# A change to a kernel

A Trainium2 kernel in Tile. Each change is traced through the code before it is run; then its result is given, and at the end why.

## The inputs

The reference program's inputs, by name, type and shape:

~~~text
x: float32 [8, 256, 128]
ctx_1024: float32 [8, 1601, 128]
mask_BxS2_bf0: bool [8, 1601]
g_xattn: float32 [1]
g_ffn: float32 [1]
L0_xattn_Wq: float32 [128, 1024]
L0_xattn_bq: float32 [1024]
L0_xattn_Wk: float32 [128, 1024]
L0_xattn_bk: float32 [1024]
L0_xattn_Wv: float32 [128, 1024]
L0_xattn_bv: float32 [1024]
L0_xattn_Wo: float32 [1024, 128]
L0_xattn_bo: float32 [128]
L0_ffn_W1: float32 [8, 128, 512]
L0_ffn_b1: float32 [8, 512]
L0_ffn_W2: float32 [8, 512, 128]
L0_ffn_b2: float32 [8, 128]
L0_ffn_Wr: float32 [128, 8]
L0_ffn_br: float32 [8]
~~~

## The kernel

This version passes the check below.

~~~python
from contextlib import ExitStack
import concourse.bass as bass
import concourse.tile as tile
from concourse import mybir
from concourse.masks import make_identity
from concourse._compat import with_exitstack
F32 = mybir.dt.float32
BF16 = mybir.dt.bfloat16
U8 = mybir.dt.uint8
AF = mybir.ActivationFunctionType
ALU = mybir.AluOpType
AX = mybir.AxisListType
PSUM = bass.MemoryType.PSUM
P = 128
B, S, D = 8, 256, 128
SK = 1601
H, DK = 16, 64
E, FF = 8, 512
NPAIR = B // 2
NC = H // 2
NHC = FF // P
EPS = 1e-5
NEG = -1e30
NEG_ALL = -1e29
U0, K0, K1, U1, SW = 1, 2, 130, 386, 387
@with_exitstack
def tile_gated_xattn_moe(
    ctx: ExitStack,
    tc: tile.TileContext,
    x, cx, mask, g_x, g_f, wq, bq, wk, bk, wv, bv, wo, bo, w1, b1, w2, b2, wr, br, out,
):
    nc = tc.nc
    const = ctx.enter_context(tc.tile_pool(name="const", bufs=1))
    p1 = ctx.enter_context(tc.tile_pool(name="p1", bufs=1))
    p2 = ctx.enter_context(tc.tile_pool(name="p2", bufs=2))
    p3 = ctx.enter_context(tc.tile_pool(name="p3", bufs=3))
    p4 = ctx.enter_context(tc.tile_pool(name="p4", bufs=4))
    ps_s = ctx.enter_context(tc.tile_pool(name="ps_s", bufs=2, space=PSUM))
    ps_t = ctx.enter_context(tc.tile_pool(name="ps_t", bufs=2, space=PSUM))
    ps_o = ctx.enter_context(tc.tile_pool(name="ps_o", bufs=1, space=PSUM))
    ps_f = ctx.enter_context(tc.tile_pool(name="ps_f", bufs=1, space=PSUM))
    ps_m = ctx.enter_context(tc.tile_pool(name="ps_m", bufs=2, space=PSUM))
    def misc(name):
        return ps_m.tile([P, 512], F32, tag="misc", name=name)
    x_sb = [const.tile([P, 4, D], F32, name=f"x_{p}") for p in range(NPAIR)]
    c_sb = [const.tile([P, 4, D], F32, name=f"c_{p}") for p in range(NPAIR)]
    def load_x(eng, p):
        eng.dma_start(
            out=x_sb[p].rearrange("p (b t) d -> p b t d", b=2),
            in_=x[2 * p : 2 * p + 2].rearrange("b (t p) d -> p b t d", p=P),
        )
    def load_c(eng, p):
        for b in range(2):
            eng.dma_start(
                out=c_sb[p][:, 2 * b : 2 * b + 2], in_=cx[2 * p + b, 0:S, :].rearrange("(t p) d -> p t d", p=P)
            )
    wq_sb = const.tile([P, H * DK], F32, name="wq_sb")
    wk_sb = const.tile([P, H * DK], F32, name="wk_sb")
    wv_sb = const.tile([P, H * DK], F32, name="wv_sb")
    wo_sb = const.tile([P, NC, D], F32, name="wo_sb")
    w1_sb = const.tile([P, E, FF], F32, name="w1_sb")
    w2_sb = const.tile([P, E, NHC, D], F32, name="w2_sb")
    wr_sb = const.tile([P, E], F32, name="wr_sb")
    bo_sb = const.tile([1, D], F32, name="bo_sb")
    br_sb = const.tile([P, E], F32, name="br_sb")
    g_sb = const.tile([P, 2], F32, name="g_sb")
    mask_sb = const.tile([P, B, S], U8, name="mask_sb")
    NB = 3 * NC + E * NHC + E
    brow = const.tile([NB, P], F32, name="brow")
    load_x(nc.sync, 0)
    load_c(nc.scalar, 0)
    nc.gpsimd.dma_start(out=mask_sb, in_=mask[:, 0:S].partition_broadcast(P))
    for i, b_ in enumerate((bq, bk, bv)):
        nc.scalar.dma_start(out=brow[i * NC : (i + 1) * NC, :], in_=b_.rearrange("(c p) -> c p", p=P))
    nc.scalar.dma_start(out=brow[24:56, :], in_=b1.rearrange("e (c p) -> (e c) p", p=P))
    nc.scalar.dma_start(out=brow[56:64, :], in_=b2)
    nc.sync.dma_start(out=wq_sb, in_=wq)
    nc.sync.dma_start(out=wk_sb, in_=wk)
    nc.sync.dma_start(out=wv_sb, in_=wv)
    nc.scalar.dma_start(out=g_sb[:, 0:1], in_=g_x.partition_broadcast(P))
    nc.scalar.dma_start(out=g_sb[:, 1:2], in_=g_f.partition_broadcast(P))
    nc.scalar.dma_start(out=br_sb, in_=br.partition_broadcast(P))
    nc.scalar.dma_start(out=bo_sb, in_=bo.rearrange("(o d) -> o d", o=1))
    nc.scalar.dma_start(out=wr_sb, in_=wr)
    nc.sync.dma_start(out=wo_sb, in_=wo.rearrange("(c p) d -> p c d", p=P))
    load_x(nc.sync, 1)
    load_c(nc.sync, 1)
    nc.sync.dma_start(out=w1_sb, in_=w1.rearrange("e d f -> d e f"))
    nc.sync.dma_start(
        out=w2_sb.rearrange("p e c d -> p (e c) d"), in_=w2.rearrange("e (c p) d -> p (e c) d", p=P)
    )
    for p in range(2, NPAIR):
        load_x(nc.sync, p)
        load_c(nc.sync, p)
    ident = const.tile([P, P], F32, name="ident")
    make_identity(nc, ident)
    ident_bf = const.tile([P, P], BF16, name="ident_bf")
    nc.vector.tensor_copy(ident_bf, ident)
    ones = const.tile([P, P], F32, name="ones")
    nc.vector.memset(ones, 1.0)
    mhalf = const.tile([P, 4], F32, name="mhalf")
    nc.vector.memset(mhalf, -0.5)
    sel = const.tile([E, E, P], F32, name="sel")
    nc.vector.tensor_copy(sel, ident[0:E, 0:E].unsqueeze(2).to_broadcast([E, E, P]))
    sel_bf = const.tile([E, E, P], BF16, name="sel_bf")
    nc.vector.tensor_copy(sel_bf, sel)
    rank = const.tile([P, E], F32, name="rank")
    for e in range(E):
        nc.vector.memset(rank[:, e : e + 1], float(E - e))
    causal = const.tile([P, SW], F32, name="causal")
    nc.gpsimd.memset(causal, 0.0)
    for at in (K0, K1 + P):
        nc.gpsimd.affine_select(
            out=causal[:, at : at + P],
            in_=causal[:, at : at + P],
            compare_op=ALU.is_ge,
            fill=NEG,
            base=0,
            pattern=[[-1, P]],
            channel_multiplier=1,
        )
    bias = const.tile([P, B, SW], BF16, name="bias")
    nc.vector.memset(bias[:, :, 0:1], 0.0)
    nc.vector.memset(bias[:, :, U0 : U0 + 1], NEG_ALL)
    nc.vector.memset(bias[:, :, U1 : U1 + 1], NEG_ALL)
    for at, n in ((K0, P), (K1, S)):
        nc.vector.scalar_tensor_tensor(
            out=bias[:, :, at : at + n],
            in0=mask_sb[:, :, 0:n],
            scalar=NEG,
            in1=causal[:, at : at + n].unsqueeze(1).to_broadcast([P, B, n]),
            op0=ALU.mult,
            op1=ALU.add,
        )
    tg = const.tile([P, 2], F32, name="tg")
    nc.scalar.activation(tg, g_sb, AF.Tanh)
    bt_ps = misc("bt_ps")
    nc.tensor.transpose(bt_ps[:, 0:NB], brow, ident[0:NB, 0:NB])
    bT = const.tile([P, NB], F32, name="bT")
    nc.vector.tensor_copy(bT, bt_ps[:, 0:NB])
    bqT = const.tile([P, NC], F32, name="bqT")
    nc.vector.tensor_scalar(bqT, bT[:, 0:NC], 0.125, None, ALU.mult)
    b2s = const.tile([P, 1], F32, name="b2s")
    nc.vector.tensor_reduce(b2s, bT[:, 56:64], AX.X, ALU.add)
    csum = const.tile([P, B, D], F32, name="csum")
    NR = (SK - S) // P
    TAIL = SK - S - NR * P
    def context_sum(b):
        rest = p2.tile([P, NR, D], F32, tag="rest", name=f"rest_{b}")
        nc.gpsimd.dma_start(out=rest, in_=cx[b, S : S + NR * P, :].rearrange("(p c) d -> p c d", c=NR))
        tail = p2.tile([TAIL, D], F32, tag="tail", name=f"tail_{b}")
        nc.gpsimd.dma_start(out=tail, in_=cx[b, S + NR * P : SK, :])
        add = nc.gpsimd.tensor_tensor
        add(rest[:, 0:5], rest[:, 0:5], rest[:, 5:10], ALU.add)
        add(rest[:, 0:2], rest[:, 0:2], rest[:, 2:4], ALU.add)
        cc = c_sb[b // 2][:, 2 * (b % 2) : 2 * (b % 2) + 2, :]
        add(rest[:, 0:2], rest[:, 0:2], cc, ALU.add)
        add(rest[:, 0], rest[:, 0], rest[:, 1], ALU.add)
        add(csum[:, b], rest[:, 0], rest[:, 4], ALU.add)
        add(csum[0:TAIL, b], csum[0:TAIL, b], tail, ALU.add)
    z0 = const.tile([B, D], F32, name="z0")
    def mean_value():
        cm_ps = misc("cm_ps")
        for b in range(B):
            nc.tensor.matmul(cm_ps[:, b : b + 1], lhsT=csum[:, b], rhs=ones[:, 0:1], start=True, stop=True)
        cm = const.tile([P, B], F32, name="cm")
        nc.vector.tensor_scalar(cm, cm_ps[:, 0:B], 1.0 / SK, None, ALU.mult)
        vm_ps = misc("vm_ps")
        for c in range(NC):
            nc.tensor.matmul(
                vm_ps[:, c * B : (c + 1) * B], lhsT=wv_sb[:, c * P : (c + 1) * P], rhs=cm, start=True, stop=True
            )
        vm = const.tile([P, NC, B], F32, name="vm")
        nc.vector.tensor_copy(vm.rearrange("p c b -> p (c b)"), vm_ps[:, 0 : NC * B])
        z_ps = misc("z_ps")
        for c in range(NC):
            nc.tensor.matmul(z_ps[0:B, 0:D], lhsT=vm[:, c], rhs=wo_sb[:, c], start=(c == 0), stop=(c == NC - 1))
        nc.vector.tensor_copy(z0, z_ps[0:B, 0:D])
    def layernorm(dst, src, name):
        st = p2.tile([P, 4, 6], F32, tag="ln_st", name=f"st_{name}")
        mv = p2.tile([P, 4, 2], F32, tag="ln_mv", name=f"mv_{name}")
        for t in range(4):
            nc.vector.bn_stats(st[:, t], src[:, t])
            nc.vector.bn_aggr(mv[:, t], st[:, t])
        ve = p2.tile([P, 4], F32, tag="ln_ve", name=f"ve_{name}")
        nc.vector.tensor_scalar(ve, mv[:, :, 1], EPS, None, ALU.add)
        rstd = p2.tile([P, 4], F32, tag="ln_rs", name=f"rs_{name}")
        nc.gpsimd.tensor_tensor(rstd, ve, mhalf, ALU.pow)
        for t in range(4):
            nc.vector.tensor_scalar(
                dst[:, t], src[:, t], mv[:, t, 0:1], rstd[:, t : t + 1], ALU.subtract, ALU.mult
            )
    def transposed(dst, src, name):
        ps = misc(f"tr_{name}")
        for t in range(4):
            nc.tensor.transpose(ps[:, t * P : (t + 1) * P], src[:, t], ident)
        nc.vector.tensor_copy(dst, ps)
    xT, cT, qT, kT, vS, attT, umask = {}, {}, {}, {}, {}, {}, {}
    def prologue(p):
        cT[p] = p2.tile([P, 512], F32, tag="cT", name=f"cT_{p}")
        transposed(cT[p], c_sb[p], f"c{p}")
        xn = p1.tile([P, 4, D], F32, tag="xn", name=f"xn_{p}")
        layernorm(xn, x_sb[p], f"x{p}")
        xT[p] = p2.tile([P, 512], F32, tag="xT", name=f"xT_{p}")
        transposed(xT[p], xn, f"x{p}")
    def project(p, c):
        cols = slice(c * P, (c + 1) * P)
        q_ps = misc(f"q_{p}_{c}")
        nc.tensor.matmul(q_ps, lhsT=wq_sb[:, cols], rhs=xT[p], start=True, stop=True)
        qT[p, c] = p3.tile([P, 512], F32, tag="qT", name=f"qT_{p}_{c}")
        nc.scalar.activation(qT[p, c], q_ps, AF.Identity, bias=bqT[:, c : c + 1], scale=0.125)
        k_ps = misc(f"k_{p}_{c}")
        nc.tensor.matmul(k_ps, lhsT=wk_sb[:, cols], rhs=cT[p], start=True, stop=True)
        kT[p, c] = p3.tile([P, 512], F32, tag="kT", name=f"kT_{p}_{c}")
        nc.scalar.activation(kT[p, c], k_ps, AF.Identity, bias=bT[:, NC + c : NC + c + 1])
        if c % 4 == 0:
            v = p2.tile([P, 4, 512], F32, tag="v", name=f"v_{p}_{c // 4}")
            for t in range(4):
                v_ps = misc(f"v_{p}_{c}_{t}")
                nc.tensor.matmul(
                    v_ps, lhsT=cT[p][:, t * P : (t + 1) * P], rhs=wv_sb[:, c * P : c * P + 512], start=True, stop=True
                )
                nc.vector.tensor_copy(v[:, t], v_ps)
            vS[p, c // 4] = v
    def where(s):
        return s // 32, (s % 32) // 4, (s % 4) // 2, s % 2
    prob, probT, out_ps = {}, {}, {}
    def scores(s):
        p, c, b, j = where(s)
        rows = slice(DK * j, DK * (j + 1))
        q, k = qT[p, c], kT[p, c]
        sc = ps_s.tile([P, 512], F32, tag="sc", name=f"sc_{s}")
        nc.tensor.matmul(sc[:, 0:SW], lhsT=ident_bf, rhs=bias[:, 2 * p + b], start=True, stop=False)
        nc.tensor.matmul(
            sc[:, K0 : K0 + P],
            lhsT=q[rows, b * S : b * S + P],
            rhs=k[rows, b * S : b * S + P],
            start=False,
            stop=False,
        )
        nc.tensor.matmul(
            sc[:, K1 : K1 + S],
            lhsT=q[rows, b * S + P : (b + 1) * S],
            rhs=k[rows, b * S : (b + 1) * S],
            start=False,
            stop=True,
        )
        nmax = p4.tile([P, 2], F32, tag="nmax", name=f"nmax_{s}")
        ssum = p4.tile([P, 2], F32, tag="ssum", name=f"ssum_{s}")
        pr = p4.tile([P, SW], F32, tag="prob", name=f"prob_{s}")
        for t, (lo, hi) in enumerate(((U0, K1), (K1, SW))):
            nc.vector.tensor_reduce(nmax[:, t : t + 1], sc[:, lo:hi], AX.X, ALU.max, negate=True)
            nc.scalar.activation(
                pr[:, lo:hi], sc[:, lo:hi], AF.Exp, bias=nmax[:, t : t + 1], accum_out=ssum[:, t : t + 1]
            )
        if c == 0 and j == 0:
            if b == 0:
                umask[p] = p2.tile([P, 4], F32, tag="um", name=f"um_{p}")
            nc.gpsimd.tensor_copy(umask[p][:, 2 * b : 2 * b + 1], pr[:, U0 : U0 + 1])
            nc.gpsimd.tensor_copy(umask[p][:, 2 * b + 1 : 2 * b + 2], pr[:, U1 : U1 + 1])
        rs = p4.tile([P, 2], F32, tag="rs", name=f"rs_{s}")
        nc.vector.reciprocal(rs, ssum)
        nc.vector.tensor_scalar(pr[:, K0:K1], pr[:, K0:K1], rs[:, 0:1], None, ALU.mult)
        nc.vector.tensor_scalar(pr[:, K1:U1], pr[:, K1:U1], rs[:, 1:2], None, ALU.mult)
        prob[s] = pr
    def turn(s):
        pr = prob.pop(s)
        ps = ps_t.tile([P, 512], F32, tag="pt", name=f"pt_{s}")
        for i in range(3):
            nc.tensor.transpose(ps[:, i * P : (i + 1) * P], pr[:, K0 + i * P : K0 + (i + 1) * P], ident)
        pt = p3.tile([P, 3 * P], F32, tag="probT", name=f"probT_{s}")
        nc.vector.tensor_copy(pt, ps[:, 0 : 3 * P])
        probT[s] = pt
    def values(s):
        p, c, b, j = where(s)
        if s % 4 == 0:
            out_ps[p, c] = ps_o.tile([P, 2, S], F32, tag="o", name=f"o_{p}_{c}")
        o = out_ps[p, c][DK * j : DK * (j + 1), b]
        pt, v = probT.pop(s), vS[p, c // 4]
        cols = slice((c % 4) * P + DK * j, (c % 4) * P + DK * (j + 1))
        nc.tensor.matmul(o, lhsT=v[:, 2 * b, cols], rhs=pt[:, 0:S], start=True, stop=False)
        nc.tensor.matmul(o[:, P:S], lhsT=v[:, 2 * b + 1, cols], rhs=pt[:, S : S + P], start=False, stop=True)
        if s % 4 == 3:
            attT[p, c] = p1.tile([P, 512], F32, tag="attT", name=f"attT_{p}_{c}", bufs=NC + 2)
            nc.vector.tensor_scalar(
                attT[p, c],
                out_ps.pop((p, c)).rearrange("p b s -> p (b s)"),
                bT[:, 2 * NC + c : 2 * NC + c + 1],
                None,
                ALU.add,
            )
    x1, x2T, route, xm, hid, acc = {}, {}, {}, {}, {}, {}
    def attention_out(p):
        zb_ps = misc(f"zb_{p}")
        for b in range(2):
            nc.tensor.matmul(zb_ps[:, b * D : (b + 1) * D], lhsT=sel[:, 2 * p + b], rhs=z0, start=True, stop=True)
        zb = p2.tile([P, 2, D], F32, tag="zb", name=f"zb_{p}")
        nc.vector.tensor_copy(zb.rearrange("p b d -> p (b d)"), zb_ps[:, 0 : 2 * D])
        y_ps = misc(f"y_{p}")
        y = p1.tile([P, 4, D], F32, tag="y", name=f"ysb_{p}")
        for t in range(4):
            yt = y_ps[:, t * D : (t + 1) * D]
            nc.tensor.matmul(yt, lhsT=ones[0:1, :], rhs=bo_sb, start=True, stop=False)
            for c in range(NC):
                nc.tensor.matmul(
                    yt, lhsT=attT[p, c][:, t * P : (t + 1) * P], rhs=wo_sb[:, c], start=False, stop=(c == NC - 1)
                )
        for t in range(4):
            nc.vector.scalar_tensor_tensor(
                y[:, t], zb[:, t // 2], umask[p][:, t : t + 1], y_ps[:, t * D : (t + 1) * D], ALU.mult, ALU.add
            )
        x1[p] = p2.tile([P, 4, D], F32, tag="x1", name=f"x1_{p}")
        nc.vector.scalar_tensor_tensor(x1[p], y, tg[:, 0:1], x_sb[p], ALU.mult, ALU.add)
    def norm2(p):
        xn = p1.tile([P, 4, D], F32, tag="xn2", name=f"xn2_{p}")
        layernorm(xn, x1[p], f"y{p}")
        x2T[p] = p2.tile([P, 512], F32, tag="x2T", name=f"x2T_{p}")
        transposed(x2T[p], xn, f"y{p}")
    def router(p):
        lg_ps = misc(f"lg_{p}")
        for t in range(4):
            nc.tensor.matmul(
                lg_ps[:, t * E : (t + 1) * E], lhsT=x2T[p][:, t * P : (t + 1) * P], rhs=wr_sb, start=True, stop=True
            )
        lg = p2.tile([P, 4, E], F32, tag="lg", name=f"lgs_{p}")
        nc.vector.tensor_tensor(
            lg,
            lg_ps[:, 0 : 4 * E].rearrange("p (t e) -> p t e", e=E),
            br_sb.unsqueeze(1).to_broadcast([P, 4, E]),
            ALU.add,
        )
        best = p2.tile([P, 4], F32, tag="best", name=f"best_{p}")
        nc.vector.tensor_reduce(best, lg, AX.X, ALU.max)
        eq = p2.tile([P, 4, E], F32, tag="eq", name=f"eq_{p}")
        nc.vector.tensor_tensor(eq, lg, best.unsqueeze(2).to_broadcast([P, 4, E]), ALU.is_equal)
        nc.vector.tensor_tensor(eq, eq, rank.unsqueeze(1).to_broadcast([P, 4, E]), ALU.mult)
        nc.vector.tensor_reduce(best, eq, AX.X, ALU.max)
        nc.vector.tensor_tensor(eq, eq, best.unsqueeze(2).to_broadcast([P, 4, E]), ALU.is_equal)
        oh_ps = misc(f"oh_{p}")
        for t in range(4):
            nc.tensor.transpose(oh_ps[0:E, t * P : (t + 1) * P], eq[:, t], ident)
        route[p] = p2.tile([E, 512], BF16, tag="route", name=f"route_{p}")
        nc.vector.tensor_copy(route[p], oh_ps[0:E, :])
    def masked(p, e):
        ps = misc(f"rb_{p}_{e}")
        nc.tensor.matmul(ps, lhsT=sel_bf[:, e], rhs=route[p], start=True, stop=True)
        xm[p, e] = p2.tile([P, 512], F32, tag="xm", name=f"xm_{p}_{e}")
        nc.vector.tensor_tensor(xm[p, e], x2T[p], ps, ALU.mult)
    def hidden(p, e, hc):
        ps = misc(f"h_{p}_{e}_{hc}")
        nc.tensor.matmul(ps, lhsT=w1_sb[:, e, hc * P : (hc + 1) * P], rhs=xm[p, e], start=True, stop=True)
        h = p3.tile([P, 512], F32, tag="h", name=f"hs_{p}_{e}_{hc}")
        at = 3 * NC + e * NHC + hc
        nc.scalar.activation(h, ps, AF.Relu, bias=bT[:, at : at + 1])
        hid[p, e, hc] = h
    def expert_out(p, e, hc):
        if e == 0 and hc == 0:
            acc[p] = ps_f.tile([P, 512], F32, tag="acc", name=f"acc_{p}")
        nc.tensor.matmul(
            acc[p],
            lhsT=w2_sb[:, e, hc],
            rhs=hid.pop((p, e, hc)),
            start=(e == 0 and hc == 0),
            stop=(e == E - 1 and hc == NHC - 1),
        )
    def finish(p):
        f = p1.tile([P, 512], F32, tag="f", name=f"f_{p}")
        nc.vector.tensor_scalar(f, acc.pop(p), b2s, tg[:, 1:2], ALU.add, ALU.mult)
        ps = misc(f"ft_{p}")
        for t in range(4):
            nc.tensor.transpose(ps[:, t * D : (t + 1) * D], f[:, t * P : (t + 1) * P], ident)
        o = p2.tile([P, 4, D], F32, tag="o", name=f"osb_{p}")
        nc.vector.tensor_tensor(
            o.rearrange("p t d -> p (t d)"), x1[p].rearrange("p t d -> p (t d)"), ps, ALU.add
        )
        nc.sync.dma_start(
            out=out[2 * p : 2 * p + 2].rearrange("b (t p) d -> p b t d", p=P),
            in_=o.rearrange("p (b t) d -> p b t d", b=2),
        )
    NS = 32 * NPAIR
    LAG = 9
    prologue(0)
    project(0, 0)
    for s in range(NS + 32 + LAG + 2):
        p, r = s // 32, s % 32
        if s < 32 and s % 4 == 1:
            context_sum(s // 4)
        if s < NS:
            scores(s)
            if r == 22 and p + 1 < NPAIR:
                prologue(p + 1)
            if s % 4 == 1 and s + 3 < NS:
                project((s + 3) // 32, ((s + 3) % 32) // 4)
        f = s - 32 - LAG
        if 0 <= f < NS:
            if f % 32 == 0:
                masked(f // 32, 0)
            hidden(f // 32, (f % 32) // NHC, f % NHC)
            if f % NHC == 1 and (f % 32) // NHC + 1 < E:
                masked(f // 32, (f % 32) // NHC + 1)
        if 0 <= s - 2 < NS:
            turn(s - 2)
        if 0 <= f - 1 < NS:
            g = f - 1
            expert_out(g // 32, (g % 32) // NHC, g % NHC)
            if g % 32 == 31:
                finish(g // 32)
        if 0 <= s - 3 < NS:
            values(s - 3)
        if s == 32:
            mean_value()
        if p >= 1 and p <= NPAIR:
            if r == 4:
                attention_out(p - 1)
            elif r == 5:
                norm2(p - 1)
            elif r == 7:
                router(p - 1)
_INS = [
    "x", "ctx_1024", "mask_BxS2_bf0", "g_xattn", "g_ffn",
    "L0_xattn_Wq", "L0_xattn_bq", "L0_xattn_Wk", "L0_xattn_bk", "L0_xattn_Wv", "L0_xattn_bv",
    "L0_xattn_Wo", "L0_xattn_bo",
    "L0_ffn_W1", "L0_ffn_b1", "L0_ffn_W2", "L0_ffn_b2", "L0_ffn_Wr", "L0_ffn_br",
]
_OUTS = [((B, S, D), "float32")]
def kernel(**inputs):
    import numpy as _np
    import concourse.bacc as _bacc
    import concourse.tile as _tile
    from concourse import mybir as _mybir
    from concourse.bass_utils import run_bass_kernel_spmd as _run
    nc = _bacc.Bacc("TRN2", target_bir_lowering=False, num_devices=1)
    arrays, args = {}, []
    for name in _INS:
        a = _np.ascontiguousarray(inputs[name])
        arrays[f"in_{name}_dram"] = a
        args.append(nc.dram_tensor(f"in_{name}_dram", a.shape, _mybir.dt.from_np(a.dtype), kind="ExternalInput").ap())
    for i, (shape, dtype) in enumerate(_OUTS):
        dt = _mybir.dt.from_np(_np.dtype(dtype))
        args.append(nc.dram_tensor(f"out_{i}_dram", shape, dt, kind="ExternalOutput").ap())
    with _tile.TileContext(nc) as tc:
        tile_gated_xattn_moe(tc, *args)
    r = _run(nc, [arrays], core_ids=[0])
    got = tuple(r.results[0][f"out_{i}_dram"] for i in range(len(_OUTS)))
    return got[0]
~~~

## The check

Each version is built for the chip and then run in the instruction-level simulator with its race detector on. The run must end, and the outputs must be finite and agree with the reference within bounds. A version can fail by a data race, a semaphore race, a deadlock, NaN or inf, wrong values, a read of memory that it has not written, or a refusal by the build. The simulator fills memory that was never written with NaN and refuses most reads of bytes that still belong to an earlier tile. Tile gives a tile its slot at its first write; tiles of one tag take their slots in the order in which the code first writes them, while other ready work may be reordered; a deadlock over slots is found when the kernel is built.

## Change 1, to the kernel above

~~~diff
--- before.py
+++ after.py
@@ -7,6 +7,7 @@
 F32 = mybir.dt.float32
 BF16 = mybir.dt.bfloat16
 U8 = mybir.dt.uint8
+I32 = mybir.dt.int32
 AF = mybir.ActivationFunctionType
 ALU = mybir.AluOpType
 AX = mybir.AxisListType
@@ -22,6 +23,12 @@
 EPS = 1e-5
 NEG = -1e30
 NEG_ALL = -1e29
+N = B * S
+NT = N // P
+NDYN = NT - 1
+ROW = 264
+WROW = 1156
+AT_W2, AT_C, AT_B1 = FF, 2 * FF, 2 * FF + D
 U0, K0, K1, U1, SW = 1, 2, 130, 386, 387
 @with_exitstack
 def tile_gated_xattn_moe(
@@ -38,8 +45,8 @@
     ps_s = ctx.enter_context(tc.tile_pool(name="ps_s", bufs=2, space=PSUM))
     ps_t = ctx.enter_context(tc.tile_pool(name="ps_t", bufs=2, space=PSUM))
     ps_o = ctx.enter_context(tc.tile_pool(name="ps_o", bufs=1, space=PSUM))
-    ps_f = ctx.enter_context(tc.tile_pool(name="ps_f", bufs=1, space=PSUM))
-    ps_m = ctx.enter_context(tc.tile_pool(name="ps_m", bufs=2, space=PSUM))
+    ps_m = ctx.enter_context(tc.tile_pool(name="ps_m", bufs=3, space=PSUM))
+    dram = ctx.enter_context(tc.tile_pool(name="dram", bufs=1, space=bass.MemoryType.DRAM))
     def misc(name):
         return ps_m.tile([P, 512], F32, tag="misc", name=name)
     x_sb = [const.tile([P, 4, D], F32, name=f"x_{p}") for p in range(NPAIR)]
@@ -58,14 +65,13 @@
     wk_sb = const.tile([P, H * DK], F32, name="wk_sb")
     wv_sb = const.tile([P, H * DK], F32, name="wv_sb")
     wo_sb = const.tile([P, NC, D], F32, name="wo_sb")
-    w1_sb = const.tile([P, E, FF], F32, name="w1_sb")
-    w2_sb = const.tile([P, E, NHC, D], F32, name="w2_sb")
+    ws = const.tile([P, E, WROW], F32, name="ws")
     wr_sb = const.tile([P, E], F32, name="wr_sb")
     bo_sb = const.tile([1, D], F32, name="bo_sb")
     br_sb = const.tile([P, E], F32, name="br_sb")
     g_sb = const.tile([P, 2], F32, name="g_sb")
     mask_sb = const.tile([P, B, S], U8, name="mask_sb")
-    NB = 3 * NC + E * NHC + E
+    NB = 3 * NC + E * NHC
     brow = const.tile([NB, P], F32, name="brow")
     load_x(nc.sync, 0)
     load_c(nc.scalar, 0)
@@ -73,7 +79,6 @@
     for i, b_ in enumerate((bq, bk, bv)):
         nc.scalar.dma_start(out=brow[i * NC : (i + 1) * NC, :], in_=b_.rearrange("(c p) -> c p", p=P))
     nc.scalar.dma_start(out=brow[24:56, :], in_=b1.rearrange("e (c p) -> (e c) p", p=P))
-    nc.scalar.dma_start(out=brow[56:64, :], in_=b2)
     nc.sync.dma_start(out=wq_sb, in_=wq)
     nc.sync.dma_start(out=wk_sb, in_=wk)
     nc.sync.dma_start(out=wv_sb, in_=wv)
@@ -85,13 +90,15 @@
     nc.sync.dma_start(out=wo_sb, in_=wo.rearrange("(c p) d -> p c d", p=P))
     load_x(nc.sync, 1)
     load_c(nc.sync, 1)
-    nc.sync.dma_start(out=w1_sb, in_=w1.rearrange("e d f -> d e f"))
-    nc.sync.dma_start(
-        out=w2_sb.rearrange("p e c d -> p (e c) d"), in_=w2.rearrange("e (c p) d -> p (e c) d", p=P)
-    )
     for p in range(2, NPAIR):
         load_x(nc.sync, p)
         load_c(nc.sync, p)
+    nc.sync.dma_start(out=ws[:, :, 0:FF], in_=w1.rearrange("e d f -> d e f"))
+    for e in range(E):
+        nc.sync.dma_start(
+            out=ws[:, e, AT_W2 : AT_W2 + FF].rearrange("p (c d) -> p c d", d=D),
+            in_=w2[e].rearrange("(c p) d -> p c d", p=P),
+        )
     ident = const.tile([P, P], F32, name="ident")
     make_identity(nc, ident)
     ident_bf = const.tile([P, P], BF16, name="ident_bf")
@@ -102,8 +109,6 @@
     nc.vector.memset(mhalf, -0.5)
     sel = const.tile([E, E, P], F32, name="sel")
     nc.vector.tensor_copy(sel, ident[0:E, 0:E].unsqueeze(2).to_broadcast([E, E, P]))
-    sel_bf = const.tile([E, E, P], BF16, name="sel_bf")
-    nc.vector.tensor_copy(sel_bf, sel)
     rank = const.tile([P, E], F32, name="rank")
     for e in range(E):
         nc.vector.memset(rank[:, e : e + 1], float(E - e))
@@ -140,8 +145,73 @@
     nc.vector.tensor_copy(bT, bt_ps[:, 0:NB])
     bqT = const.tile([P, NC], F32, name="bqT")
     nc.vector.tensor_scalar(bqT, bT[:, 0:NC], 0.125, None, ALU.mult)
-    b2s = const.tile([P, 1], F32, name="b2s")
-    nc.vector.tensor_reduce(b2s, bT[:, 56:64], AX.X, ALU.add)
+    b2_sb = const.tile([E, D], F32, name="b2_sb")
+    nc.scalar.dma_start(out=b2_sb, in_=b2)
+    nc.vector.tensor_copy(
+        ws[:, :, AT_B1 : AT_B1 + NHC], bT[:, 3 * NC : 3 * NC + E * NHC].rearrange("p (e c) -> p e c", c=NHC)
+    )
+    rb1 = const.tile([P, E * NHC], F32, name="rb1")
+    nc.vector.tensor_scalar(rb1, bT[:, 3 * NC : 3 * NC + E * NHC], 0.0, None, ALU.max)
+    ones_bf = const.tile([P, P], BF16, name="ones_bf")
+    nc.vector.memset(ones_bf, 1.0)
+    before = const.tile([P, P], BF16, name="before")
+    nc.gpsimd.memset(before, 1.0)
+    nc.gpsimd.affine_select(
+        out=before, in_=before, compare_op=ALU.is_gt, fill=0.0, base=0, pattern=[[1, P]], channel_multiplier=-1
+    )
+    def counted(name, shape, pattern, base=0, mult=0):
+        i = const.tile([P, *shape], I32, name=f"{name}_i")
+        nc.gpsimd.iota(i, pattern=pattern, base=base, channel_multiplier=mult)
+        f = const.tile([P, *shape], F32, name=name)
+        nc.vector.tensor_copy(f, i)
+        return i, f
+    _, lane = counted("lane", [1], [[0, 1]], 0, 1)
+    _, first = counted("first", [E], [[N, E]])
+    _, fills = counted("fills", [E, NDYN], [[0, E], [P, NDYN]], P)
+    _, num_i = counted("num_i", [NDYN, E], [[1, NDYN], [0, E]])
+    _, num_e = counted("num_e", [NDYN, E], [[0, NDYN], [1, E]])
+    token_i, _ = counted("token", [NT], [[P, NT]], 0, 1)
+    upto = const.tile([P, E, E], F32, name="upto")
+    nc.vector.memset(upto, 0.0)
+    for e in range(E):
+        nc.vector.memset(upto[:, e, 0 : e + 1], 1.0)
+    rows = const.tile([P, NT, ROW], F32, name="rows")
+    nc.vector.tensor_copy(rows[:, :, 2 * D : 2 * D + 1].bitcast(I32), token_i.unsqueeze(2))
+    nc.vector.memset(rows[:, :, 2 * D + 1 : ROW], 0.0)
+    to_i = const.tile([P, E + NDYN], I32, name="to_i")
+    nc.gpsimd.memset(to_i, 2 * N)
+    cb = [const.tile([P, E], F32, name=f"cb_{p}") for p in range(NPAIR)]
+    store = dram.tile([E * N, ROW], F32, name="store")
+    out_rows = out.rearrange("b s d -> (b s) d")
+    blank = const.tile([P, 2 * ROW], F32, name="blank")
+    nc.gpsimd.memset(blank, 0.0)
+    by_part = store.rearrange("(p g r) c -> p g (r c)", p=P, r=2)
+    for g in range(8):
+        nc.sync.dma_start(out=by_part[:, 8 * g : 8 * g + 8], in_=blank.unsqueeze(1).to_broadcast([P, 8, 2 * ROW]))
+    def others():
+        part = ws[:, :, AT_C : AT_C + D]
+        for e in range(E):
+            pr = p2.tile([P, NHC, D], F32, tag="rest", name=f"pr_{e}")
+            w = ws[:, e, AT_W2 : AT_W2 + FF].rearrange("p (c d) -> p c d", d=D)
+            r = rb1[:, e * NHC : (e + 1) * NHC].unsqueeze(2).to_broadcast([P, NHC, D])
+            nc.gpsimd.tensor_tensor(pr, w, r, ALU.mult)
+            nc.gpsimd.tensor_tensor(pr[:, 0:2], pr[:, 0:2], pr[:, 2:4], ALU.add)
+            nc.gpsimd.tensor_tensor(part[:, e], pr[:, 0], pr[:, 1], ALU.add)
+        zero = p2.tile([P, E, D], F32, tag="rest", name="zero")
+        for h in range(2):
+            ps = misc(f"zero_{h}")
+            nc.tensor.matmul(
+                ps, lhsT=ones, rhs=part[:, 4 * h : 4 * h + 4], start=True, stop=True
+            )
+            nc.vector.tensor_copy(zero[:, 4 * h : 4 * h + 4].rearrange("p e d -> p (e d)"), ps)
+        all_ps = misc("all_ps")
+        nc.tensor.matmul(all_ps[:, 0:D], lhsT=ones[0:E, :], rhs=b2_sb, start=True, stop=True)
+        total = const.tile([P, D], F32, name="total")
+        nc.vector.tensor_copy(total, all_ps[:, 0:D])
+        for e in range(E):
+            nc.vector.tensor_tensor(total, total, zero[:, e], ALU.add)
+        nc.vector.tensor_tensor(zero, total.unsqueeze(1).to_broadcast([P, E, D]), zero, ALU.subtract)
+        nc.vector.tensor_scalar(ws[:, :, AT_C : AT_C + D], zero, tg[:, 1:2], None, ALU.mult)
     csum = const.tile([P, B, D], F32, name="csum")
     NR = (SK - S) // P
     TAIL = SK - S - NR * P
@@ -289,7 +359,7 @@
                 None,
                 ALU.add,
             )
-    x1, x2T, route, xm, hid, acc = {}, {}, {}, {}, {}, {}
+    x2T = {}
     def attention_out(p):
         zb_ps = misc(f"zb_{p}")
         for b in range(2):
@@ -309,11 +379,12 @@
             nc.vector.scalar_tensor_tensor(
                 y[:, t], zb[:, t // 2], umask[p][:, t : t + 1], y_ps[:, t * D : (t + 1) * D], ALU.mult, ALU.add
             )
-        x1[p] = p2.tile([P, 4, D], F32, tag="x1", name=f"x1_{p}")
-        nc.vector.scalar_tensor_tensor(x1[p], y, tg[:, 0:1], x_sb[p], ALU.mult, ALU.add)
+        nc.vector.scalar_tensor_tensor(
+            rows[:, 4 * p : 4 * p + 4, D : 2 * D], y, tg[:, 0:1], x_sb[p], ALU.mult, ALU.add
+        )
     def norm2(p):
-        xn = p1.tile([P, 4, D], F32, tag="xn2", name=f"xn2_{p}")
-        layernorm(xn, x1[p], f"y{p}")
+        xn = rows[:, 4 * p : 4 * p + 4, 0:D]
+        layernorm(xn, rows[:, 4 * p : 4 * p + 4, D : 2 * D], f"y{p}")
         x2T[p] = p2.tile([P, 512], F32, tag="x2T", name=f"x2T_{p}")
         transposed(x2T[p], xn, f"y{p}")
     def router(p):
@@ -335,53 +406,150 @@
         nc.vector.tensor_tensor(eq, lg, best.unsqueeze(2).to_broadcast([P, 4, E]), ALU.is_equal)
         nc.vector.tensor_tensor(eq, eq, rank.unsqueeze(1).to_broadcast([P, 4, E]), ALU.mult)
         nc.vector.tensor_reduce(best, eq, AX.X, ALU.max)
-        nc.vector.tensor_tensor(eq, eq, best.unsqueeze(2).to_broadcast([P, 4, E]), ALU.is_equal)
-        oh_ps = misc(f"oh_{p}")
-        for t in range(4):
-            nc.tensor.transpose(oh_ps[0:E, t * P : (t + 1) * P], eq[:, t], ident)
-        route[p] = p2.tile([E, 512], BF16, tag="route", name=f"route_{p}")
-        nc.vector.tensor_copy(route[p], oh_ps[0:E, :])
-    def masked(p, e):
-        ps = misc(f"rb_{p}_{e}")
-        nc.tensor.matmul(ps, lhsT=sel_bf[:, e], rhs=route[p], start=True, stop=True)
-        xm[p, e] = p2.tile([P, 512], F32, tag="xm", name=f"xm_{p}_{e}")
-        nc.vector.tensor_tensor(xm[p, e], x2T[p], ps, ALU.mult)
-    def hidden(p, e, hc):
-        ps = misc(f"h_{p}_{e}_{hc}")
-        nc.tensor.matmul(ps, lhsT=w1_sb[:, e, hc * P : (hc + 1) * P], rhs=xm[p, e], start=True, stop=True)
-        h = p3.tile([P, 512], F32, tag="h", name=f"hs_{p}_{e}_{hc}")
-        at = 3 * NC + e * NHC + hc
-        nc.scalar.activation(h, ps, AF.Relu, bias=bT[:, at : at + 1])
-        hid[p, e, hc] = h
-    def expert_out(p, e, hc):
-        if e == 0 and hc == 0:
-            acc[p] = ps_f.tile([P, 512], F32, tag="acc", name=f"acc_{p}")
-        nc.tensor.matmul(
-            acc[p],
-            lhsT=w2_sb[:, e, hc],
-            rhs=hid.pop((p, e, hc)),
-            start=(e == 0 and hc == 0),
-            stop=(e == E - 1 and hc == NHC - 1),
-        )
-    def finish(p):
-        f = p1.tile([P, 512], F32, tag="f", name=f"f_{p}")
-        nc.vector.tensor_scalar(f, acc.pop(p), b2s, tg[:, 1:2], ALU.add, ALU.mult)
-        ps = misc(f"ft_{p}")
-        for t in range(4):
-            nc.tensor.transpose(ps[:, t * D : (t + 1) * D], f[:, t * P : (t + 1) * P], ident)
-        o = p2.tile([P, 4, D], F32, tag="o", name=f"osb_{p}")
+        hot = p2.tile([P, 4, E], BF16, tag="hot", name=f"hot_{p}")
+        nc.vector.tensor_tensor(hot, eq, best.unsqueeze(2).to_broadcast([P, 4, E]), ALU.is_equal)
+        n_ps = misc(f"n_{p}")
+        for t in range(4):
+            at = n_ps[:, t * E : (t + 1) * E]
+            nc.tensor.matmul(at, lhsT=before, rhs=hot[:, t], start=True, stop=(t == 0))
+            for u in range(t):
+                nc.tensor.matmul(at, lhsT=ones_bf, rhs=hot[:, u], start=False, stop=(u == t - 1))
+        for u in range(4):
+            nc.tensor.matmul(n_ps[:, 4 * E : 5 * E], lhsT=ones_bf, rhs=hot[:, u], start=(u == 0), stop=(u == 3))
+        start = first if p == 0 else cb[p - 1]
+        at = p2.tile([P, 4, E], F32, tag="at", name=f"at_{p}")
         nc.vector.tensor_tensor(
-            o.rearrange("p t d -> p (t d)"), x1[p].rearrange("p t d -> p (t d)"), ps, ALU.add
-        )
-        nc.sync.dma_start(
-            out=out[2 * p : 2 * p + 2].rearrange("b (t p) d -> p b t d", p=P),
-            in_=o.rearrange("p (b t) d -> p b t d", b=2),
-        )
+            at,
+            n_ps[:, 0 : 4 * E].rearrange("p (t e) -> p t e", e=E),
+            start.unsqueeze(1).to_broadcast([P, 4, E]),
+            ALU.add,
+        )
+        nc.vector.tensor_tensor(at, at, hot, ALU.mult)
+        pos = p2.tile([P, 4], F32, tag="pos", name=f"pos_{p}")
+        nc.vector.tensor_reduce(pos, at, AX.X, ALU.add)
+        pos_i = p2.tile([P, 4], I32, tag="pos_i", name=f"posi_{p}")
+        nc.vector.tensor_copy(pos_i, pos)
+        nc.vector.tensor_tensor(cb[p], n_ps[:, 4 * E : 5 * E], start, ALU.add)
+        for t in range(4):
+            nc.gpsimd.indirect_dma_start(
+                out=store,
+                out_offset=bass.IndirectOffsetOnAxis(ap=pos_i[:, t : t + 1], axis=0),
+                in_=rows[:, 4 * p + t],
+                in_offset=None,
+                bounds_check=E * N - 1,
+                oob_is_err=True,
+            )
+    valid, chunk_of, expert_of = {}, {}, {}
+    def plan():
+        n = const.tile([P, E], F32, name="n_of")
+        nc.vector.tensor_tensor(n, cb[NPAIR - 1], first, ALU.subtract)
+        ok = const.tile([P, E + NDYN], F32, name="ok")
+        nc.vector.tensor_tensor(ok[:, 0:E], n, lane.to_broadcast([P, E]), ALU.is_gt)
+        big = const.tile([P, E, NDYN], F32, name="big")
+        nc.vector.tensor_tensor(big, n.unsqueeze(2).to_broadcast([P, E, NDYN]), fills, ALU.is_gt)
+        m = const.tile([P, E], F32, name="m_of")
+        nc.vector.tensor_reduce(m, big, AX.X, ALU.add)
+        tri = const.tile([P, E, E], F32, name="tri")
+        nc.vector.tensor_tensor(tri, upto, m.unsqueeze(1).to_broadcast([P, E, E]), ALU.mult)
+        end = const.tile([P, E], F32, name="end_of")
+        nc.vector.tensor_reduce(end, tri, AX.X, ALU.add)
+        wide = const.tile([P, NDYN, E], F32, name="wide")
+        nc.vector.tensor_tensor(wide, end.unsqueeze(1).to_broadcast([P, NDYN, E]), num_i, ALU.is_le)
+        whose = const.tile([P, NDYN], F32, name="whose")
+        nc.vector.tensor_reduce(whose, wide, AX.X, ALU.add)
+        nc.vector.tensor_scalar(whose, whose, float(E - 1), None, ALU.min)
+        nc.vector.tensor_tensor(wide, num_e, whose.unsqueeze(2).to_broadcast([P, NDYN, E]), ALU.is_equal)
+        nc.vector.tensor_tensor(m, m, end, ALU.subtract)
+        both = const.tile([P, NDYN, E], F32, name="both")
+        nc.vector.tensor_tensor(both, wide, m.unsqueeze(1).to_broadcast([P, NDYN, E]), ALU.mult)
+        k = const.tile([P, NDYN], F32, name="k_of")
+        nc.vector.tensor_reduce(k, both, AX.X, ALU.add)
+        nc.vector.scalar_tensor_tensor(k, k, 1.0, num_i[:, :, 0], ALU.add, ALU.add)
+        nc.vector.tensor_tensor(wide, wide, n.unsqueeze(1).to_broadcast([P, NDYN, E]), ALU.mult)
+        left = const.tile([P, NDYN], F32, name="left")
+        nc.vector.tensor_reduce(left, wide, AX.X, ALU.add)
+        nc.vector.scalar_tensor_tensor(left, k, -float(P), left, ALU.mult, ALU.add)
+        nc.vector.tensor_tensor(ok[:, E:], left, lane.to_broadcast([P, NDYN]), ALU.is_gt)
+        ok_i = const.tile([P, E + NDYN], I32, name="ok_i")
+        nc.vector.tensor_copy(ok_i, ok)
+        nc.vector.scalar_tensor_tensor(k, whose, float(NT), k, ALU.mult, ALU.add)
+        to_load = const.tile([P, 2, NDYN], I32, name="to_load")
+        nc.vector.tensor_copy(to_load[:, 0], k)
+        nc.vector.tensor_copy(to_load[:, 1], whose)
+        valid[0] = ok_i
+        chunk_of[0] = to_load
+    chunks = store.rearrange("(c p) r -> c p r", p=P)
+    loaded, weights, xsT, hT = {}, {}, {}, {}
+    NCH = E + NDYN
+    def fetch(i):
+        r = p4.tile([P, ROW], F32, tag="prob", name=f"sorted_{i}")
+        if i < E:
+            nc.sync.dma_start(out=r, in_=chunks[i * NT])
+            weights[i] = ws[:, i]
+        else:
+            j = i - E
+            e = nc.sync.value_load(chunk_of[0][0:1, 1, j : j + 1], min_val=0, max_val=E - 1)
+            w = p2.tile([P, WROW], F32, tag="v", name=f"wd_{i}")
+            nc.sync.dma_start(out=w, in_=ws[:, bass.ds(e, 1), :].rearrange("p o r -> p (o r)"))
+            weights[i] = w
+            c = nc.sync.value_load(chunk_of[0][0:1, 0, j : j + 1], min_val=0, max_val=E * NT - 1)
+            nc.sync.dma_start(out=r, in_=chunks[bass.ds(c, 1)].rearrange("o p r -> (o p) r"))
+        loaded[i] = r
+    def first_layer(i):
+        r, w = loaded[i], weights[i]
+        nc.vector.copy_predicated(to_i[:, i : i + 1], valid[0][:, i : i + 1], r[:, 2 * D : 2 * D + 1].bitcast(I32))
+        ps = misc(f"xs_{i}")
+        nc.tensor.transpose(ps[:, 0:P], r[:, 0:D], ident)
+        xsT = p2.tile([P, P], F32, tag="xsT", name=f"xsT_{i}")
+        nc.vector.tensor_copy(xsT, ps[:, 0:P])
+        h_ps = ps_s.tile([P, 512], F32, tag="sc", name=f"hs_{i}")
+        for c in range(NHC):
+            nc.tensor.matmul(
+                h_ps[:, c * P : (c + 1) * P], lhsT=w[:, c * P : (c + 1) * P], rhs=xsT, start=True, stop=True
+            )
+        h = p3.tile([P, NHC, P], F32, tag="qT", name=f"h_{i}")
+        for c in range(NHC):
+            nc.scalar.activation(
+                h[:, c], h_ps[:, c * P : (c + 1) * P], AF.Relu, bias=w[:, AT_B1 + c : AT_B1 + c + 1]
+            )
+        hT[i] = h
+        nc.gpsimd.tensor_tensor(r[:, D : 2 * D], r[:, D : 2 * D], w[:, AT_C : AT_C + D], ALU.add)
+    def second_layer(i):
+        r, w, h = loaded.pop(i), weights.pop(i), hT.pop(i)
+        ps = ps_t.tile([P, 512], F32, tag="pt", name=f"ys_{i}")
+        for c in range(NHC):
+            nc.tensor.matmul(
+                ps[:, 0:D],
+                lhsT=h[:, c],
+                rhs=w[:, AT_W2 + c * D : AT_W2 + (c + 1) * D],
+                start=(c == 0),
+                stop=(c == NHC - 1),
+            )
+        o = p3.tile([P, D], F32, tag="o", name=f"o_{i}")
+        nc.vector.scalar_tensor_tensor(o, ps[:, 0:D], tg[:, 1:2], r[:, D : 2 * D], ALU.mult, ALU.add)
+        nc.gpsimd.indirect_dma_start(
+            out=out_rows,
+            out_offset=bass.IndirectOffsetOnAxis(ap=to_i[:, i : i + 1], axis=0),
+            in_=o,
+            in_offset=None,
+            bounds_check=N - 1,
+            oob_is_err=False,
+        )
+    def experts():
+        plan()
+        for i in range(3):
+            fetch(i)
+        for i in range(NCH + 1):
+            if i + 3 < NCH:
+                fetch(i + 3)
+            if i < NCH:
+                first_layer(i)
+            if i >= 1:
+                second_layer(i - 1)
     NS = 32 * NPAIR
-    LAG = 9
     prologue(0)
     project(0, 0)
-    for s in range(NS + 32 + LAG + 2):
+    for s in range(NS + 8):
         p, r = s // 32, s % 32
         if s < 32 and s % 4 == 1:
             context_sum(s // 4)
@@ -391,24 +559,14 @@
                 prologue(p + 1)
             if s % 4 == 1 and s + 3 < NS:
                 project((s + 3) // 32, ((s + 3) % 32) // 4)
-        f = s - 32 - LAG
-        if 0 <= f < NS:
-            if f % 32 == 0:
-                masked(f // 32, 0)
-            hidden(f // 32, (f % 32) // NHC, f % NHC)
-            if f % NHC == 1 and (f % 32) // NHC + 1 < E:
-                masked(f // 32, (f % 32) // NHC + 1)
         if 0 <= s - 2 < NS:
             turn(s - 2)
-        if 0 <= f - 1 < NS:
-            g = f - 1
-            expert_out(g // 32, (g % 32) // NHC, g % NHC)
-            if g % 32 == 31:
-                finish(g // 32)
         if 0 <= s - 3 < NS:
             values(s - 3)
         if s == 32:
             mean_value()
+        if s == 36:
+            others()
         if p >= 1 and p <= NPAIR:
             if r == 4:
                 attention_out(p - 1)
@@ -416,6 +574,7 @@
                 norm2(p - 1)
             elif r == 7:
                 router(p - 1)
+    experts()
 _INS = [
     "x", "ctx_1024", "mask_BxS2_bf0", "g_xattn", "g_ffn",
     "L0_xattn_Wq", "L0_xattn_bq", "L0_xattn_Wk", "L0_xattn_bk", "L0_xattn_Wv", "L0_xattn_bv",
~~~

### Trace

1. Hunks in order.
- Constants: `N` = 2048, `NT` = 16, `NDYN` = 15, `ROW` = 264, `WROW` = 1156, `AT_W2` = 512, `AT_C` = 1024, `AT_B1` = 1152.
- Pools: `ps_f` removed, `ps_m` goes to 3 slots, a DRAM pool added.
- `w1_sb` and `w2_sb` merge into `ws` [128, 8, 1156]; `NB` becomes 56; the `b2` rows of `brow` and `sel_bf` go.
- New constants, `rows`, `to_i`, `cb`, DRAM `store` [16384, 264] with a zero fill, and `others()`, which uses tag "rest".
- `attention_out` and `norm2` write into `rows`; `router` computes positions and scatters into `store`.
- New `plan`, `fetch`, `first_layer`, `second_layer`, `experts`, on tags "prob" (p4), "v" (p2), "qT" (p3), "sc", "pt", "xsT", "o" (p3).
- The main loop runs to `NS + 8`; `others()` runs at s = 36; `experts()` follows the loop.

2. PSUM. `ps_s` 2 + `ps_t` 2 + `ps_o` 1 ([128, 2, 256] fp32 = 2 KiB) + `ps_m` 3 = 8 banks, which is all of them and fits.

3. SBUF change in bytes per partition.
- Added: `ws` 36992, `rows` 16896, `blank` 2112, `b2_sb` 512, `rb1` 128, `ones_bf` and `before` 512, the counted tiles about 3200, `upto` 256, `total` 512, the `plan` tiles about 2300.
- Also added: "xsT" 1024, "o" in p3 1536, and the small router tags about 500. The sum is about 66500.
- Removed: `w1_sb` and `w2_sb` 32768, `sel_bf` 2048, "x1" 4096, "xn2" 2048, "route" 2048, "xm" 4096, "h" 6144, "f" 2048, "o" in p2 4096. The sum is 59392.
- Reused tags do not grow: `sorted` 1056 ≤ 1548, `wd` 4624 ≤ 8192, `zero` 4096 ≤ 5120.
- New total: const about 110 KiB, p1 24 KiB, p2 about 43 KiB, p3 18 KiB, p4 about 6.3 KiB. That is about 201 KiB against about 208 KiB usable, so it fits with a modest margin.

4. Who writes `ws` before it is read?
- Columns 0:512 and 512:1024 come from the DMAs, and 1152:1156 from `bT[:, 24:56]`.
- Columns 1024:1152 are written by `part[:, e]` in `others()` and again by the final `tensor_scalar`.
- All 1156 columns are written before `fetch` copies `ws[:, ds(e,1), :]`.
- `rows` columns 0:128 come from `norm2`, 128:256 from `attention_out`, 256 from `token_i`, and 257:264 from the memset. Every byte is covered before the scatter at r = 7.
- The `store` fill covers g = 64 groups of 2 rows on 128 partitions = 16384 rows, the whole tensor.

5. `others()` on tag "rest" (2 slots). The tiles `pr_0` to `pr_7` each finish being read within their own trip. `zero` then takes a free slot, and every `context_sum` tile was done by s = 29. No cycle forms. The constant it builds is the sum of all `b2` plus relu(b1)·W2 over the other experts, times `tg[:, 1:2]`. This matches the old form, in which a masked token still passed relu(b1) through the experts it had not chosen.

6. `router` PSUM flags. Group t starts with `start=True`, which clears the written-bits of the bank but not the data, as the Trainium skill "PSUM — Partial Sum Buffer" states. Each group ends before the next one starts, so the earlier columns keep their sums. With `before[k, m]` = 1 for m > k, the count is the number of earlier tokens on the same expert, plus `first` = e·2048. Positions are unique and at most 16383.

7. Main loop bounds. The last trip is s = 135, so p = 4 and r = 7, and `router(3)` runs. `values(127)` runs at s = 130, before `attention_out(3)` at s = 132. The shortened range loses nothing.

8. Tag "prob" in `experts()`, 4 slots. The order of issue in the code is:
- before the loop: fetch 0, 1, 2;
- i = 0: fetch 3, first(0);
- i = 1: fetch 4, first(1), second(0);
- i = 2: fetch 5, first(2), second(1).

`sorted_4` is the fifth tile and needs the slot of `sorted_0`, last read in second(0) by `scalar_tensor_tensor(o, ..., r[:, D : 2 * D], ...)`. Can second(0) finish without fetch 4? It needs first(0), `ws` and a "pt" slot, and none of these waits on fetch 4. Since ready work may be reordered, fetch 4 simply waits for that release.

9. The same test for later trips. `sorted_{i+3}` needs the release of `sorted_{i-1}`, made by second(i−1), which needs only fetch(i−1) and first(i−1). Those are earlier tiles of every tag involved: "qT" `h`, "sc", "misc", "xsT", "pt" and "o". Dependence always points to a lower index, so tag "prob" alone has no cycle.

10. Tag "v", 2 slots, `wd_8` to `wd_22`.
- `wd_8` is fetched at i = 5 and `wd_9` at i = 6; both find slots once the `values` tiles are released.
- `wd_10`, written in the code at i = 7, needs the slot of `wd_8`, released by second(8).
- second(8) needs first(8), `sorted_8` and `wd_8`; `sorted_8` needs second(4).
- Is `sorted_10` a blocker? It needs second(6) only. `sorted_11` needs second(7), and `sorted_12` needs second(8).
- No edge runs from chunk 8 to `wd_10`, so the data and slot graph is acyclic and the prefetch depth merely shrinks to two.
- The last trips behave alike: `wd_22` waits for second(20).

11. A remaining risk sits on the sync engine. Each dynamic fetch issues `value_load`, the `wd` DMA, another `value_load` and the `sorted` DMA. If these kept code order on that queue, `wd_10` would block only the fetches after it, and `sorted_8` and `wd_8` stand ahead of it. Chunk 8 completes on the other engines, so strict order on that queue also drains. There are 30 loaded values; the Trainium skill does not say how many registers the sequencer has.

12. `plan()` arithmetic.
- `fills` = 128, 256, …, 1920, so m = ceil(n/128) − 1 extra chunks per expert (0 for an expert with no tokens), and the sum is at most 15.
- `whose[j]` counts experts with `end` ≤ j, clamped to 7, and k = j − (end − m) + 1.
- For n₀ = 300: m = 2, j = 0 gives k = 1 and `left` = 172, and j = 1 gives k = 2 and `left` = 44. Both are right.
- For a spare j, `whose` = 7 and k > m₇, so `left` ≤ 0 and every lane is invalid. The largest k is 14 − 0 + 1 = 15, giving chunk 7·16 + 15 = 127 = `max_val`, in bounds.

13. Invalid lanes and output writes. `to_i` keeps 4096 where `valid` is 0, above `bounds_check=N - 1`, with `oob_is_err=False`, so those lanes write nothing. They read zeroed rows of `store`, so the values stay finite. Each token appears in one valid lane, so all 2048 output rows are written once and no index repeats among the landing writes.

14. Ordering and operands.
- `store` is a pool tile, so Tile orders fill, then scatter, then `fetch` reads. The fill is issued on sync and the scatters on GpSimd, and the tile dependency joins them.
- `out` is a plain DRAM tensor hit by 23 indirect scatters that name the whole of `out_rows`; their rows are disjoint by step 13.
- The GpSimd ops touch SBUF only.
- `scalar_tensor_tensor(o, ps, ...)` has a single PSUM input.
- The `copy_predicated` operands all start at partition 0.
- The bf16 matmuls pair bf16 with bf16.
- In `first_layer`, the GpSimd add into `r[:, D : 2 * D]` precedes its read in second(i) through the tile dependency.

15. Weighing. No fault is certain on the printed lines. The slot over-subscription on "prob" and "v" looked like a deadlock, but every wait points to a lower chunk. The riskiest new access is the dynamic read `chunks[bass.ds(c, 1)]` of `store`. It is closed by the full zero fill through `by_part`, by the tile dependency on the scatters, and by the bound of 127 in step 12. Lesser risks are a build refusal over registers, dynamic SBUF slicing or space. The forecast is a pass.

Verdict before the run: it passes the check (chance of passing: 57 in 100).

### Result

The version passed the check. It also gave the right result on a Trainium2 chip.

## Why change 1 passed

A near version read memory that it had not written, or went out of bounds:

~~~text
RuntimeError: Attempt to read data for sbuf tensor ws_96 (id: 18) accessed memory that's partially uninitialized
~~~

From that version to this one:

~~~diff
--- before.py
+++ after.py
@@ -28,5 +28,5 @@
 NDYN = NT - 1
 ROW = 264
-WROW = 1160
+WROW = 1156
 AT_W2, AT_C, AT_B1 = FF, 2 * FF, 2 * FF + D
 U0, K0, K1, U1, SW = 1, 2, 130, 386, 387
@@ -184,4 +184,9 @@
     store = dram.tile([E * N, ROW], F32, name="store")
     out_rows = out.rearrange("b s d -> (b s) d")
+    blank = const.tile([P, 2 * ROW], F32, name="blank")
+    nc.gpsimd.memset(blank, 0.0)
+    by_part = store.rearrange("(p g r) c -> p g (r c)", p=P, r=2)
+    for g in range(8):
+        nc.sync.dma_start(out=by_part[:, 8 * g : 8 * g + 8], in_=blank.unsqueeze(1).to_broadcast([P, 8, 2 * ROW]))
     def others():
         part = ws[:, :, AT_C : AT_C + D]
~~~

The easiest place to break is the whole-row copy in `fetch`: `nc.sync.dma_start(out=w, in_=ws[:, bass.ds(e, 1), :]...)` reads all `WROW` columns of one expert. Static chunks read only slices of `ws[:, i]`; this DMA reads everything.

The writers of `ws` cover 0:512 (the `w1` DMA), 512:1024 (the `w2[e]` DMAs), 1024:1152 (`others()`) and 1152:1156 (the `tensor_copy` to `AT_B1 : AT_B1 + NHC`). `WROW = 1156` equals `AT_B1 + NHC` = 1152 + 4, so no column is left over.

The near version had `WROW = 1160`. Columns 1156:1160 had no writer, which fits "ws_96 ... partially uninitialized". The message names no instruction; in the printed code this DMA is the only read of `ws` that reaches those columns. The rule comes from the check and the message: a DMA's read must cover written bytes only, even when no later instruction uses them.

The fill through `by_part` closes a second gap of that kind. `fetch` reads whole 128-row chunks of `store`, while the scatters write only 2048 of its 16384 rows. The fill covers 128 × 64 × 2 = 16384 rows. The message does not name `store`, and no run of a version lacking only the fill is shown.

The chip result is a separate run, and it was right.

The trace in hindsight. Step 4 decided it: it counted the `ws` writers to 1156 and the `store` fill to 16384 rows. Step 15 ranked the `store` read riskiest; the near run tripped on `ws`.

Step 3 is false: "const about 110 KiB", "about 201 KiB". Recount without padding: const about 115 KiB (it also holds `cm`, `vm`, `z0`), p1 24, p2 about 43, p3 18, p4 6: about 206 KiB, within 2 KiB of about 208, so the margin is thin and not modest.

Step 13 rested on unprinted behaviour of `oob_is_err=False`, step 14 on Tile ordering the indirect scatters into `store`, step 11 on an unknown register count. The result settles these, space and the slot waits for this input.

To carry over. When several operands are packed into one tile and a DMA copies a whole row or chunk of it, add up the written column and row ranges against the declared width: padding columns and unfilled rows are read too.
